# A change to a kernel

A Trainium2 kernel in raw Bass. Each change is traced through the code before it is run; then its result is given, and at the end why.

## The inputs

From the reference program:

~~~python
kernel_name = 'mk_xattn_ffn_d2_seqx_r4_af35d9'
~~~

The reference program's inputs, by name, type and shape:

~~~text
x: float32 [1, 2048, 256]
ctx_1024: float32 [1, 1601, 256]
mask_Bx1x1xS2_ff1: float32 [1, 1, 1, 1601]
mask_BxS2_bf0: bool [1, 1601]
L0_xattn_wq: float32 [256, 256]
L0_xattn_bq: float32 [256]
L0_xattn_wk: float32 [256, 256]
L0_xattn_bk: float32 [256]
L0_xattn_wv: float32 [256, 256]
L0_xattn_bv: float32 [256]
L0_xattn_wo: float32 [256, 256]
L0_xattn_bo: float32 [256]
L0_ffn_g_shared: float32 [256]
L0_ffn_W1_s: float32 [2, 256, 1024]
L0_ffn_b1_s: float32 [2, 1024]
L0_ffn_W2_s: float32 [2, 1024, 256]
L0_ffn_b2_s: float32 [2, 256]
L0_ffn_g_routed: float32 [256]
L0_ffn_W1_r: float32 [8, 256, 1024]
L0_ffn_b1_r: float32 [8, 1024]
L0_ffn_W2_r: float32 [8, 1024, 256]
L0_ffn_b2_r: float32 [8, 256]
L0_ffn_centroids: float32 [256, 8]
L1_xattn_Wq: float32 [256, 256]
L1_xattn_bq: float32 [256]
L1_xattn_Wk: float32 [256, 256]
L1_xattn_bk: float32 [256]
L1_xattn_Wv: float32 [256, 256]
L1_xattn_bv: float32 [256]
L1_xattn_Wo: float32 [256, 256]
L1_xattn_bo: float32 [256]
L1_ffn_theta: float32 [256, 256]
L1_ffn_phi: float32 [256, 256]
L1_ffn_theta_noise: float32 [256, 256]
L1_ffn_phi_noise: float32 [256, 256]
~~~

## The kernel

This version passes the check below. Parts that the changes do not touch are left out, as marked.

~~~python
import concourse.bass as bass
from concourse import mybir
from contextlib import ExitStack
F32 = mybir.dt.float32
BF16 = mybir.dt.bfloat16
F16 = mybir.dt.float16
U8 = mybir.dt.uint8
ALU = mybir.AluOpType
ACT = mybir.ActivationFunctionType
AX = mybir.AxisListType
P = 128
S = 2048
KV = 1601
D = 256
DH = D // P
H = 16
HD = D // H
NT = S // P
KT = (KV + P - 1) // P
KLAST = KV - (KT - 1) * P
CH = 512
NC = S // CH
TPC = CH // P
GROUP = 32
QH = P // GROUP
NQ = H // QH
UNITS = NC * NQ
PARTS = 2
PRODUCTS = ((0, 0), (0, 1), (1, 0))
HALF = P // 2
BLOCK_HEADS = P // HD
E_S, E_R = 2, 8
# ... lines 33 to 35 left out
KCH = [(n, min(CH, KV - n)) for n in range(0, KV, CH)]
BCH = [(n, CH) for n in range(0, KV - CH, CH)] + [(KV - 66, 66)]
# ... lines 38 to 40 left out
MASK_ROW = SHIFT_ROW + PARTS
STACK = MASK_ROW + PARTS
WSCALE = 64.0
# ... lines 44 to 48 left out
PIECE = DH * HID // 2
HPIECE = PIECE // 2
# ... lines 51 to 62 left out
FIRST_CUT = [sum(CUTS_OF[:u]) for u in range(UNITS + 1)]
# ... lines 64 to 69 left out
FILLS = 14
WARM = 24
# ... lines 72 to 87 stand in the diff
def m_of(t):
    return KLAST if t == KT - 1 else P
def side_pieces(layer):
    order = []
    for c in range(NC + 1):
        done, ahead = c >= 1, c + 1 < NC
        turns = [("turn", c + 1, 0), ("turn", c + 1, 1)] if ahead else []
# ... lines 95 to 105 stand in the diff
    for b in range(2):
        for j in range(QH):
            eng.dma_start(wo[GROUP * j + HD * b:GROUP * j + HD * (b + 1), :, :],
                          w.wo.rearrange("(i b j r) n -> b j r i n", i=DH, b=2, j=QH)[b, j]).then_inc(wo_loaded, 16)
    with nc.allow_non_contiguous_dma("a bias per row of values"):
        for b in range(2):
            for j in range(QH):
                eng.dma_start(bvp[GROUP * j + HD * b:GROUP * j + HD * (b + 1), :],
                              w.bv.rearrange("(i b j r) -> b j r i", i=DH, b=2, j=QH)[b, j]).then_inc(bv_loaded, 16)
def attention(nc, g, layer):
    w = g.attn[layer]
    first = layer == 0
    at = side_pieces(layer)
    with ExitStack() as es:
        sb = lambda name, shape, dt: es.enter_context(nc.sbuf_tensor(f"{name}_{layer}", shape, dt))
        sem = lambda name: nc.alloc_semaphore(name=f"{name}_{layer}")
        kraw = sb("kst", [P, H // 2, KV + 1], F32)
        kst = kraw[:].bitcast(F16)
        v = sb("v", [P, KT, NQ, QH, GROUP], F32)
        prob = sb("prob", [P, P_RING, QH, CH], F32)
# ... lines 126 to 154 left out
        flags = sb("flags", [1, 4], F32)
        warm = sb("warm", [1, 2], F32)
# ... lines 157 to 162 stand in the diff
            logit = sb("logit", [P, TPC, 2 * E_R], F32)
            more = sb("more", [P, 2 * CH], F32)
        qst = g.zone[:].bitcast(F16).rearrange("p (b i s) -> p b i s", b=Q_RING, i=2)[:, :, :, 0:CH]
        flat_prob = prob[:].rearrange("p b j s -> p (b j s)")
        ctx = flat_prob[:, 0:KT * D].rearrange("p (t d) -> p t d", d=D)
        wk = flat_prob[:, KT * D:KT * D + 2 * D].rearrange("p (c n) -> p c n", c=DH)
        wv = flat_prob[:, KT * D + 2 * D:KT * D + 4 * D].rearrange("p (c n) -> p c n", c=DH)
# ... lines 170 to 172 left out
        if not first:
            wk, wv, wq = (g.pre[:, n:n + 2 * D].rearrange("p (c n) -> p c n", c=DH) for n in (0, 2 * D, 9 * D))
# ... lines 175 to 185 left out
        osum = late[:, 2 * CH:3 * CH]
# ... lines 187 to 189 left out
        if first:
            piece = [late[:, 6 * CH:7 * CH], late[:, 7 * CH:8 * CH], more[:, 0:CH]]
# ... lines 192 to 196 left out
        else:
            power = late[:, 6 * CH:14 * CH].rearrange("p (t d) -> p t d", d=D)
            back0 = qraw[:].rearrange("p o r (n d) -> p (o r n) d", d=D)
            home = [back0] + [kraw[:, :, KV // 2 + 2 + c * D:KV // 2 + 2 + (c + 1) * D] for c in range(NC - 1)]
            back = g.ctxT[:].rearrange("p h k -> p (h k)")[:, 0:GATHERS * D].rearrange("p (n d) -> p n d", d=D)
        banks = g.banks
# ... lines 203 to 208 stand in the diff
        slow_score = [banks[:, 4 * i:4 * i + 4, :].rearrange("p b s -> p (b s)") for i in range(2)]
        tailbank = [score[0][:, 0, :], score[0][:, 1, :], score[1][:, 0, :], score[1][:, 1, :]]
        x_loaded = [sem(f"x_loaded{c}") for c in range(NC)]
# ... lines 212 to 214 left out
        prepared, sel_ready, v_cleared, mask_step, maskt_ready, heads_ready = (
            sem(n) for n in ("prepared", "sel_ready", "v_cleared", "mask_step", "maskt_ready", "heads_ready"))
        mask_stored, shift_stored, b_loaded, q_stored = (sem(n) for n in ("mask_stored", "shift_stored", "b_loaded", "q_stored"))
        shifts_loaded, m_shifted = sem("shifts_loaded"), sem("m_shifted")
        k_loaded = [sem(f"k_loaded{q}") for q in range(NQ)]
        q_loaded = [sem(f"q_loaded{b}") for b in range(Q_RING)]
        turned, untangled, projected, high_ready, k_split = (
            sem(n) for n in ("turned", "untangled", "projected", "high_ready", "k_split"))
        brow_ready, a_done, a_ready, product_ready, normed, sized = (
            sem(n) for n in ("brow_ready", "a_done", "a_ready", "product_ready", "normed", "sized"))
        widest_ready, flag_step, v_projected, v_ready = (
            sem(n) for n in ("widest_ready", "flag_step", "v_projected", "v_ready"))
# ... lines 227 to 232 stand in the diff
        side_done, side_free = sem("side_done"), sem("side_free")
        bo_added, ostat_step, ovar_ready, pool_step, orstd_ready, oscale_step = (
# ... lines 235 to 248 left out
        else:
# ... lines 250 to 253 left out
            tail_step, tail_high, squared = (sem(n) for n in ("tail_step", "tail_high", "squared"))
# ... lines 255 to 260 left out
        bounds = [("y", o, n) for o in range(DH) for n in range(len(BCH))]
# ... lines 262 to 267 left out
        NCT = DH * len(KCH) if first else 0
# ... lines 269 to 271 left out
        def lanes_of(a, s):
            return slice(HALF * a + s, HALF * a + SHIFT_ROW, len(K_STACK))
        def stack_rows(dram, part, quad, k0, k1):
            o, half = quad // 2, quad % 2
            rows = dram[part, o * P:(o + 1) * P, k0:k1]
            return rows.rearrange("(r t i a) k -> t a r i k", r=HD, t=2, a=2)[half]
# ... lines 278 to 284 stand in the diff
        def packed(c, i):
            return scratch[:] if i == 0 and c % 2 else hpk[:, i, :]
        def loads_of(u):
            b, n = u % Q_RING, u // Q_RING
            return Q_FIRST[b] + Q_LOADS * n if b < NQ else Q_LOADS * (n + 1)
        def sides_before(u):
            return sum(unit_of(*name) < u for name in at)
# ... lines 292 to 296 left out
        def beside(b):
            return v[:].rearrange("p t (i b) j n -> p t b i j n", b=2)[:, :, b, :, :, HD * (1 - b):HD * (2 - b)]
# ... lines 299 to 321 left out
        def _(sp):
# ... lines 323 to 330 left out
            def load_queries(u):
# ... lines 332 to 334 left out
                for s, part in enumerate(Q_STACK):
                    rows = stack_rows(g.q_dram, part, quad, c * CH, (c + 1) * CH)
                    for a in range(2):
                        sp.dma_start(qst[lanes_of(a, s), b, :, :], rows[a]).then_inc(q_loaded[b], 16)
            def load_shifts(u):
                b, c, quad = u % Q_RING, u // NQ, u % NQ
                rows = g.shift_dram[:, quad * QH:(quad + 1) * QH, c * CH:(c + 1) * CH].rearrange("p (i a) k -> a p i k", a=2)
                for a in range(2):
                    sp.dma_start(qst[HALF * a + SHIFT_ROW:HALF * a + STACK, b, :, :], rows[a]).then_inc(q_loaded[b], 16)
            def load_cut(k):
                e, q, half = piece_of(k)
                if q < DH:
                    src = g.w1_of(e)[q * P:(q + 1) * P, half * HPIECE:(half + 1) * HPIECE]
# ... lines 348 to 540 left out
        def _(pool):
            def clear_values():
# ... lines 543 to 553 stand in the diff
                nc.gpsimd.affine_select(out=g.ident[:], in_=g.ident[:], compare_op=ALU.not_equal, fill=1.0,
                                        base=0, pattern=[[-1, P]], channel_multiplier=1).then_inc(prepared, 1)
# ... lines 556 to 558 left out
                nc.gpsimd.affine_select(out=g.lane[:], in_=g.lane[:], compare_op=ALU.is_ge, fill=0.0, base=0,
                                        pattern=[[-GROUP, QH]], channel_multiplier=1).then_inc(sel_ready, 1)
                pool.wait_ge(sel_ready, 3)
                nc.gpsimd.affine_select(out=g.lane[:], in_=g.lane[:], compare_op=ALU.is_ge, fill=0.0, base=HD - 1,
                                        pattern=[[GROUP, QH]], channel_multiplier=-1).then_inc(sel_ready, 1)
# ... lines 564 to 678 left out
        def _(act):
# ... lines 680 to 687 left out
            def untangle_context(n):
                act.wait_ge(turned, n + 1)
                n0, wd = KCH[n // DH]
                nc.scalar.activation(g.ctxT[:, n % DH, n0:n0 + wd], turn[n % 2][:, 0:wd], ACT.Copy).then_inc(untangled, 1)
            def high_weights():
                loaded(wq_loaded, 32)
                nc.scalar.activation(wqp[:, 0], wq, ACT.Copy, scale=QSCALE).then_inc(wq_high, 1)
            def untangle_queries():
                for h in range(DH):
                    act.wait_ge(turned, NCT + h + 1)
                    nc.scalar.activation(xpT[:, 0, h, :], turn[h], ACT.Copy).then_inc(turn_high, 1)
            def high_part(kind, o, n):
                if job[kind, o, n] >= done_before:
                    act.wait_ge(projected, job[kind, o, n] + 1 - done_before)
                if kind == "k":
                    n0, wd = KCH[n]
                    dst, bias = kparts[:, o, 0, n0:n0 + wd], bqk[:, 1, o:o + 1]
                else:
                    wd = CH
                    dst, bias = qparts[:, o, 0, :], bqk[:, 0, o:o + 1]
                nc.scalar.activation(dst, pj[job[kind, o, n] % 3][:, 0:wd], ACT.Identity, bias=bias).then_inc(high_ready, 1)
# ... lines 709 to 719 stand in the diff
            loaded(b_loaded, 32)
            for n in range(len(KCH)):
# ... lines 722 to 729 left out
            def table_of_exponentials():
                nc.scalar.activation(warm[0:1, 0:1], bqk[0:1, 0, 0:1], ACT.Exp, scale=0.0)
            if first:
                act.wait_ge(k_split, len(KCH))
                load_keys(act, 0, range(2, len(K_STACK)))
# ... lines 735 to 741 stand in the diff
                    if t == KT - V_LATE:
                        table_of_exponentials()
                    values(t)
            else:
                for n in range(len(KCH)):
                    high_part("k", 1, n)
# ... lines 748 to 754 stand in the diff
                for t in range(V_BEFORE, V_BETWEEN):
                    values(t)
                for o in range(DH):
                    high_part("q", o, 0)
                act.wait_ge(q_split, 1)
                for s in range(len(Q_STACK)):
# ... lines 761 to 775 stand in the diff
                for k in range(EARLY * HT):
                    act.wait_ge(early_hidden, k + 1)
                    if k >= HB:
                        act.wait_ge(early_split, k - HB + 1)
                    for dst in (g.hid[:, k % HB, :], g.hh[:, k // HT, k % HT, :]):
                        nc.scalar.activation(dst, banks[:, HB + k % HB, :], ACT.Gelu, bias=g.b1[:, 0, k % HT:k % HT + 1],
                                             scale=1.0 / WSCALE).then_inc(early_gelu, 1)
            if not first:
                def root(a, b):
                    act.wait_ge(power_ready, b)
                    nc.scalar.activation(power[:, a:b, :], power[:, a:b, :], ACT.Sqrt, scale=1.0 / WSCALE ** 2).then_inc(rooted, 1)
# ... lines 787 to 801 left out
        def _(dve):
# ... lines 803 to 848 left out
            def low_part(kind, o, n):
                dve.wait_ge(high_ready, high[kind, o, n] + 1)
                if kind == "k":
                    n0, wd = KCH[n]
# ... lines 853 to 858 left out
            def bound_product(o, n):
                n0, wd = BCH[n]
# ... lines 861 to 875 left out
            if first:
# ... lines 877 to 886 left out
                nc.vector.tensor_scalar(g.lanes[:, 1:2], g.lanes[:, 0:1], -1.0, 1.0, ALU.mult, ALU.add).then_inc(prepared, 1)
                query_statistics(0)
            def mask_parts():
# ... lines 890 to 894 left out
                nc.vector.scalar_tensor_tensor(maskt[:], maskt[:], -1.0, maskt[:], ALU.mult, ALU.max).then_inc(mask_step, 1)
                dve.wait_ge(mask_step, 4)
                nc.vector.reduce_max(sizes[0:KT, 2:3], maskt[:], AX.X).then_inc(sized, 1)
            def bound_matrix():
                if first:
                    dve.wait_ge(heads_ready, 3)
                dve.wait_ge(a_done, 1)
# ... lines 902 to 907 stand in the diff
                for n in range(len(KCH)):
# ... lines 909 to 912 left out
                    low_part("k", 1, n)
# ... lines 914 to 921 stand in the diff
                for n in range(len(KCH)):
# ... lines 923 to 926 left out
                bound_matrix()
# ... lines 928 to 933 stand in the diff
                combine_tile(3)
# ... lines 935 to 1003 left out
            def take(name, c, i):
                dve.wait_ge(side_done, at[name, c, i] + 1)
                return side_bank(name, c, i)
            def invert_sums(sums, into, b, signal, n):
                blocks = sums.shape[1] // GROUP
                by_query = into.rearrange("p (n r) -> p n r", r=GROUP)
                nc.vector.transpose(into, sums).then_inc(signal, 1)
                dve.wait_ge(signal, n + 1)
                nc.vector.reciprocal(inverse[:, 0:blocks], by_query[:, :, HD * (1 - b)]).then_inc(signal, 1)
# ... lines 1013 to 1023 stand in the diff
                invert_sums(osum, spread, b, chain_step, 4 * u)
                nc.vector.scalar_tensor_tensor(osum if b else packed(c, i), osum, g.lanes[:, b:b + 1], spread,
                                               ALU.mult, ALU.mult).then_inc(chain_step, 1)
                dve.wait_ge(chain_step, 4 * u + 4)
                if b:
                    if u == 1:
                        dve.wait_ge(bv_loaded, 16 * 2 * QH)
                    nc.vector.scalar_tensor_tensor(packed(c, i), packed(c, i), bvp[:, i:i + 1], osum, ALU.add, ALU.add).then_inc(hpk_done, 1)
                    dve.wait_ge(hpk_done, 2 * c + i + 1)
            def cut(k):
                e, q, _ = piece_of(k)
                i = k % C_RING
                scale = gains[:, e // E_R, q:q + 1] if q < DH else WSCALE
# ... lines 1037 to 1060 left out
            def split_query(c, o):
                bank = take("query", c, o)
# ... lines 1063 to 1069 left out
            def add_projection(c, i):
                bank = take("out", c, i)
# ... lines 1072 to 1084 left out
            def out_normalise(c):
# ... lines 1086 to 1092 left out
                scale = oscale if first else orstd
# ... lines 1094 to 1102 left out
            def take_turned(c, h):
                bank = take("xturn", c, h)
# ... lines 1105 to 1109 left out
            def take_logits(c):
                bank = take("logit", c, 0)
# ... lines 1112 to 1118 left out
            def take_wave(c, i):
                bank = take("wave", c, i)
# ... lines 1121 to 1139 left out
            if first:
# ... lines 1141 to 1149 left out
                nc.vector.scalar_tensor_tensor(centp[:, :, 0, E_R:2 * E_R], g.cent[:], WSCALE, centp[:, :, 0, 0:E_R],
                                               ALU.mult, ALU.subtract).then_inc(cent_step, 1)
            for u in range(UNITS):
# ... lines 1153 to 1158 stand in the diff
                        query_statistics(c + 1)
# ... lines 1160 to 1165 stand in the diff
                    cuts(u, 1, 4)
                    if done:
                        add_projection(c - 1, 0)
                    cuts(u, 4, CUTS)
                if first and q == 1:
                    cuts(u, 0, 1)
                    if done:
# ... lines 1173 to 1191 left out
                if first and q == 3:
# ... lines 1193 to 1195 left out
                    if done:
# ... lines 1197 to 1199 left out
                if not first and q == 0:
                    if u == 0:
# ... lines 1202 to 1207 stand in the diff
                    if done and c + 2 < NC:
                        query_statistics(c + 2)
                    if done:
                        add_projection(c - 1, 0)
                if not first and q == 1:
                    if done:
# ... lines 1214 to 1221 left out
                if not first and q == 2:
# ... lines 1223 to 1229 left out
                    if done:
# ... lines 1231 to 1233 left out
                    if done and c + 2 < NC:
                        normalise(c + 2)
                if not first and q == 3:
                    if done:
# ... lines 1238 to 1248 stand in the diff
                    done += 1
                    invert_sums(osum[:, cols], spread[:, cols], 1, tail_step, done + 1)
                    nc.vector.scalar_tensor_tensor(osum[:, cols], osum[:, cols], g.lanes[:, 1:2], spread[:, cols],
                                                   ALU.mult, ALU.mult).then_inc(tail_step, 1)
                    dve.wait_ge(tail_step, done + 5)
                    done += 5
                    nc.vector.scalar_tensor_tensor(hpk[:, 1, cols], hpk[:, 1, cols], bvp[:, 1:2], osum[:, cols], ALU.add, ALU.add).then_inc(hpk_done, 1)
            def last_waves():
                for i in range(TPC):
                    n = (NC - 1) * TPC + i
                    dve.wait_ge(squared, i + 1)
                    nc.vector.tensor_tensor(power[:, n, :], square[i % 2][:, 0:D], square[i % 2][:, D:2 * D], ALU.add).then_inc(power_ready, 1)
# ... lines 1261 to 1297 left out
            split_early(3 * HB + 1, EARLY * HT)
        @block.tensor
        def _(pe):
            def turn_x():
                pe.wait_ge(xn_ready, TPC)
                if first:
                    pe.wait_ge(untangled, NCT)
                for h in range(DH):
                    for i in range(TPC):
                        last = nc.tensor.transpose(turn[h][:, i * P:(i + 1) * P], xn[:, i, h * P:(h + 1) * P], g.ident[:])
                    last.then_inc(turned, 1)
            def turn_ctx(n):
                pe.wait_ge(ctx_loaded[n // DH], 16)
                if n >= 2:
                    pe.wait_ge(untangled, n - 1)
                n0, wd = KCH[n // DH]
                for i in range((wd + P - 1) // P):
                    t = n0 // P + i
                    m = m_of(t)
                    last = nc.tensor.transpose(turn[n % 2][:, i * P:i * P + m], ctx[0:m, t, n % DH * P:(n % DH + 1) * P], g.ident[0:m, 0:m])
# ... lines 1318 to 1329 left out
            def project_keys(o, n):
                n0, wd = KCH[n]
                bank = claim(("k", o, n))
# ... lines 1333 to 1344 left out
            def bound_matrix():
                pe.wait_ge(wq_loaded if first else g.pre_loaded, 32 if first else PRE_LOADS)
                pe.wait_ge(brow_ready, 1)
                for o in range(DH):
                    cols = slice(o * P, (o + 1) * P)
# ... lines 1350 to 1353 left out
            def bound(o, n):
                n0, wd = BCH[n]
                bank = claim(("y", o, n))
# ... lines 1357 to 1366 left out
            if first:
                pe.wait_ge(prepared, 2)
# ... lines 1369 to 1373 left out
            for n in range(done_before, len(KCH)):
                if first:
# ... lines 1376 to 1378 left out
                    pe.wait_ge(untangled, DH * (n + 1))
                project_keys(0, n)
            if first:
                turn_x()
# ... lines 1383 to 1395 stand in the diff
                for o in range(DH):
                    project_queries(o)
                pe.wait_ge(a_ready, 1)
# ... lines 1399 to 1404 stand in the diff
                    if i:
                        norm(i - 1)
                    for t in rest[i * len(rest) // len(bounds):(i + 1) * len(rest) // len(bounds)]:
                        project_values(t)
                norm(len(bounds) - 1)
                for t in range(KT - V_LATE, KT):
# ... lines 1411 to 1416 stand in the diff
                pe.wait_ge(high_ready, high["k", DH - 1, len(KCH) - 1] + 1)
# ... lines 1418 to 1431 left out
                pe.wait_ge(untangled, DH)
# ... lines 1433 to 1440 left out
            if first:
                first_products()
            else:
                later_products()
            with safe_is_off(pe):
                pe.wait_ge(v_ready, KT)
                with pe.Fori(1, NC) as c:
                    pe.wait_ge(m_xn, c * TPC)
# ... lines 1449 to 1458 left out
                with pe.Fori(0, H) as h:
                    with pe.Fori(0, NC) as c:
                        pe.wait_ge(m_loaded, h * (16 * M_LOADS) + 16 * M_LOADS)
                        pe.wait_ge(m_qloaded, h * (16 * M_QLOADS * NC) + c * (16 * M_QLOADS) + 16 * M_QLOADS)
                        for i in range(TPC):
                            pe.wait_ge(m_topped, h * NT + c * TPC + (i + 1))
                            for n0, wd in KCH:
                                last = nc.tensor.matmul(slow_score[i % 2][:, n0:n0 + wd], slow_qst[0:STACK, i * P:(i + 1) * P],
                                                        slow_kst[0:STACK, n0:n0 + wd], start=True, stop=True)
                            last.then_inc(m_scored, 1)
# ... lines 1469 to 1501 stand in the diff
                u, n = unit_of(name, c, i), at[name, c, i]
                if u < UNITS:
                    if u:
                        pe.wait_ge(out_read, u)
                    if n >= 2:
                        pe.wait_ge(side_free, n - 1)
                else:
                    pe.wait_ge(exp_done, UNITS * PAIRS)
                    pe.wait_ge(side_free, n - len(tailbank) + 1)
                return side_bank(name, c, i)
            def project_out(c, i, n, k):
                if n == 0 and k == 0:
                    begin("out", c, i)
                    if c == 0 and i == 0:
                        pe.wait_ge(wo_loaded, 16 * 2 * QH)
                    pe.wait_ge(hpk_done, 2 * (c + 1) + (i if c == NC - 1 and not first else 0))
                bank = side_bank("out", c, i)
# ... lines 1519 to 1522 left out
            def turn_tokens(name, c, h, source):
                bank = begin(name, c, h)
# ... lines 1525 to 1534 left out
            def logits(c):
                bank = begin("logit", c, 0)
# ... lines 1537 to 1544 left out
            def wave(c, i, h):
# ... lines 1546 to 1549 left out
                    last = nc.tensor.matmul(side_bank("wave", c, i), xpT[:, b, h, i * P:(i + 1) * P], g.wave[:, a, h, :],
                                            start=(h == 0 and k == 0), stop=(h == DH - 1 and k == len(PRODUCTS) - 1))
# ... lines 1552 to 1554 left out
            def plan(c, q):
                ahead, done = c + 1 < NC, c >= 1
                turns = [("turn", c + 1, 0), ("turn", c + 1, 1)] if ahead else []
                outs = [("out", c - 1, i, n, k) for i in range(DH) for n in range(2) for k in range(DH)] if done else []
                asked = [("query", c + 1, o, k) for o in range(DH) for k in range(DH)] if ahead else []
                back = [("xturn", c - 1, 0), ("xturn", c - 1, 1)] if done else []
                waves = [("wave", c - 1, i, h) for i in range(TPC) for h in range(DH)] if done and not first else []
                logit = [("logit", c - 1)] if done and first else []
                if first:
                    pieces = (outs[0:4], outs[4:8] + turns, asked[0:2] + back, asked[2:4] + logit)[q]
                else:
                    pieces = (turns + outs[0:4], outs[4:8] + asked[0:2], asked[2:4] + back + waves[0:2], waves[2:8])[q]
                times = SIDES_AT[layer][q]
                if not first and not done:
# ... lines 1569 to 1576 stand in the diff
                    turn_tokens(name, c, at_piece[0], xn)
                if name == "out":
                    project_out(c, *at_piece)
                if name == "query":
                    query(c, *at_piece)
                if name == "xturn":
                    if at_piece[0] == 0:
                        pe.wait_ge(on_ready, TPC * (c + 1))
                    turn_tokens(name, c, at_piece[0], on)
                if name == "logit":
                    logits(c)
                if name == "wave":
                    wave(c, *at_piece)
            for G in range(S_RING):
                scores(G)
            pe.wait_ge(v_ready, KT)
# ... lines 1593 to 1604 stand in the diff
            outputs(UNITS - 1, KT - 1)
            def hidden_ahead(a, b):
                for k in range(a, b if first else a):
                    if k == 0:
                        pe.wait_ge(exp_done, UNITS * PAIRS)
                        pe.wait_ge(side_free, sides_before(UNITS))
# ... lines 1611 to 1613 left out
                    if k == 2:
                        pe.wait_ge(out_read, UNITS)
# ... lines 1616 to 1652 left out
def experts(nc, g):
    UNITS = E_S * NC
# ... lines 1655 to 1663 left out
    with ExitStack() as es:
        sb = lambda name, shape, dt: es.enter_context(nc.sbuf_tensor(f"{name}_d", shape, dt))
        sem = lambda name: es.enter_context(nc.semaphore(f"{name}_d"))
# ... lines 1667 to 1670 left out
        turns = sb("turns", [P, DH, 2, D], F32)
        xs = sb("xs", [P, SUB, 2 * D], F16)
        before = sb("before", [P, (g.pre_at - nc.sbuf_base) // 4], F32)
        kept = sb("kept", [P, 11 * D], F32)
        rows = sb("rows", [P, NT, 2, D], F16)
        lower = sb("lower", [P, E_R, E_R], F32)
        earlier = sb("earlier", [P, P], F32)
# ... lines 1678 to 1713 left out
        exp_done, sines_ready, sines_split = sem("exp_done"), sem("sines_ready"), sem("sines_split")
# ... lines 1715 to 2083 left out
def program(nc, a, out):
# ... lines 2085 to 2091 left out
        w.wq, w.wk, w.wv, w.wo = (a[f"L{layer}_xattn_{n}"] for n in names)
# ... lines 2093 to 2099 left out
    g.k_dram = nc.dram_tensor("k_parts", [PARTS, D, KV], F16).ap()
    g.q_dram = nc.dram_tensor("q_parts", [PARTS, D, S], F16).ap()
    g.shift_dram = nc.dram_tensor("shift_parts", [2 * PARTS, H, S], F16).ap()
    g.mask_dram = nc.dram_tensor("mask_parts", [2 * PARTS, KV], F16).ap()
    g.w_dram = nc.dram_tensor("weight_parts", [NE, 4, P, 2 * PIECE], F16).ap()
# ... lines 2105 to 2111 left out
        sb = lambda name, shape, dt: es.enter_context(nc.sbuf_tensor(name, shape, dt))
# ... lines 2113 to 2117 left out
        g.banks = es.enter_context(nc.psum_tensor("banks", [P, BANKS, CH], F32))
# ... lines 2119 to 2124 left out
        g.lanes = sb("lanes", [P, 2], F32)
# ... lines 2126 to 2128 left out
        g.ctxT = sb("ctxT", [P, DH, KV], F32)
# ... lines 2130 to 2137 left out
        wide, pairs = 4 * 2 * PIECE * 2, (H // 2 - 2) * (KV + 1) * 4 - PARTS * DH * 2 * D * 2
# ... lines 2139 to 2149 left out
        g.wave = sb("wave", [P, PARTS, DH, 2 * D], F16)
# ... lines 2151 to 2181 left out
~~~

## The check

Each version is built for the chip and then run in the instruction-level simulator with its race detector on. The run must end, and the outputs must be finite and agree with the reference within bounds. A version can fail by a data race, a semaphore race, a deadlock, NaN or inf, wrong values, a read of memory that it has not written, or a refusal by the build. The simulator fills memory that was never written with NaN and refuses most reads of bytes that still belong to an earlier tile.

## Change 1, to the kernel above

~~~diff
--- before.py
+++ after.py
@@ -72,16 +72,18 @@
 LN_EPS = 1e-5
 RMS_EPS = float(2.0 ** -23)
 ROUND = 1.5 * 2.0 ** 23
-PAIRS = 2 * KT
+PAIRS = 2 * (KT - 1) + 1
+PACKED = PAIRS - 1
 S_RING = 2
 BANKS = 8
 P_RING = 3
 Q_RING = 5
 GATHERS = 2 * TPC
 FIRST_GATHERS = 2
-SIDES_AT = [((6, 7, 9, 10), (2, 3, 5, 6, 8, 9), (2, 4, 6, 8), (2, 4, 6)),
-            ((2, 4, 6, 7, 9, 10), (2, 4, 5, 7, 9, 10), (2, 4, 6, 8, 10, 11), (2, 4, 5, 7, 8, 10))]
-LATE_AT = ((), (7, 9), (2, 4, 6, 8), ())
+LAST_AT = 2
+SIDES_AT = [((6, 7, 9, 10), (3, 4, 6, 7, 9, 10), (3, 5, 7, 9), (4, 6, 8)),
+            ((3, 5, 7, 8, 10, 11), (3, 5, 6, 8, 10, 11), (3, 5, 7, 8, 10, 11), (3, 5, 6, 8, 9, 11))]
+LATE_AT = ((), (7, 9), (3, 5, 7, 9), ())
 TWO_PI = 6.283185307179586
 class Core:
     pass
@@ -95,11 +97,16 @@
         outs = [("out", c - 1, 0), ("out", c - 1, 1)] if done else []
         asked = [("query", c + 1, 0), ("query", c + 1, 1)] if ahead else []
         back = [("xturn", c - 1, 0), ("xturn", c - 1, 1)] if done else []
+        lasts = [[("last", c, q)] if c < NC else [] for q in range(NQ)]
+        waves = [("wave", c - 1, i) for i in range(TPC)] if done else []
         if layer == 0:
-            order += outs + turns + asked[:1] + back + asked[1:] + ([("logit", c - 1, 0)] if done else [])
+            order += lasts[0] + outs[:1] + lasts[1] + outs[1:] + turns + lasts[2] + asked[:1] + back
+            order += lasts[3] + asked[1:] + ([("logit", c - 1, 0)] if done else [])
+        elif c == 0:
+            order += lasts[0] + lasts[1] + turns + lasts[2] + asked + lasts[3]
         else:
-            order += turns + outs if c >= 1 else outs + turns
-            order += asked + back + ([("wave", c - 1, i) for i in range(TPC)] if done else [])
+            order += lasts[0] + turns + outs[:1] + lasts[1] + outs[1:] + asked[:1]
+            order += lasts[2] + asked[1:] + back + waves[:1] + lasts[3] + waves[1:]
     return {name: n for n, name in enumerate(order)}
 def load_projection(nc, eng, w, wo, bo, bvp, wo_loaded, bo_loaded, bv_loaded):
     eng.dma_start(bo[:], w.bo.rearrange("(a n) -> a n", a=1).broadcast_to([P, D])).then_inc(bo_loaded, 16)
@@ -157,6 +164,8 @@
         top = sb("top", [P, 2, NT], F32)
         topparts = sb("topparts", [P, PARTS, NT], F16)
         inverse = sb("inverse", [P, CH // GROUP], F32)
+        lastexp = sb("lastexp", [P, CH // GROUP], F32)
+        vlast = sb("vlast", [P, DH, 2], F32)
         if first:
             gains = sb("gains", [P, 2, DH], F32)
             centp = sb("centp", [P, DH, 2, 2 * E_R], F16)
@@ -203,6 +212,7 @@
         score = [banks[:, 2 * i:2 * i + 2, :] for i in range(S_RING)]
         outp = [banks[:, 2 * S_RING + 2 * i:2 * S_RING + 2 * i + 2, :] for i in range(2)]
         project = [banks[:, BANKS - 2 + i, :] for i in range(2)]
+        lastp = project[0][:, D:D + 2 * DH].rearrange("p (i b) -> p i b", i=DH)
         turn = [score[0][:, 0, :], score[0][:, 1, :]]
         pj = [banks[:, 2 + i, :] for i in range(3)]
         nrm = banks[:, 5, :]
@@ -227,6 +237,8 @@
         stat_step, var_ready, rstd_ready, xn_ready, q_split = (
             sem(n) for n in ("stat_step", "var_ready", "rstd_ready", "xn_ready", "q_split"))
         scores_done, exp_done, pv_done = sem("scores_done"), sem("exp_done"), sem("pv_done")
+        last_projected, last_ready, last_exp, last_spread = (
+            sem(n) for n in ("last_projected", "last_ready", "last_exp", "last_spread"))
         wo_loaded, bv_loaded, bo_loaded = ((sem("wo_loaded"), sem("bv_loaded"), sem("bo_loaded")) if first
                                            else (g.wo_loaded, g.bv_loaded, g.bo_loaded))
         half_read, out_read, chain_step, hpk_done = sem("half_read"), sem("out_read"), sem("chain_step"), sem("hpk_done")
@@ -278,7 +290,13 @@
         def unit_of(name, c, i):
             return {"out": NQ * (c + 1) + i, "turn": NQ * (c - 1) + (first or c == 1), "query": NQ * (c - 1) + (2 if c == 1 and not first else 1 + i + first),
                     "xturn": NQ * (c + 1) + 2,
-                    "logit": NQ * (c + 1) + 3, "wave": NQ * (c + 1) + 2 + min(i, 1)}[name]
+                    "logit": NQ * (c + 1) + 3, "wave": NQ * (c + 1) + 2 + min(i, 1), "last": NQ * c + i}[name]
+        def packed_half(j):
+            return j % 2 if j < 2 else 1 - j % 2
+        def last_tile(a, j):
+            return KT - 1 if a == packed_half(j) else KT - 2
+        def exps_before(u, t):
+            return PAIRS * u + 2 * t
         def side_bank(name, c, i):
             u = unit_of(name, c, i)
             return outp[(u + 1) % 2][:, at[name, c, i] % 2, :] if u < UNITS else tailbank[at[name, c, i] % len(tailbank)]
@@ -543,11 +561,6 @@
                 for b in range(2):
                     nc.gpsimd.memset(beside(b), 1.0).then_inc(v_cleared, 1)
                 pool.wait_ge(v_cleared, 2)
-                nc.gpsimd.memset(v[HALF:P, KT - 1], 0.0).then_inc(v_cleared, 1)
-                for b in range(2):
-                    pool.wait_ge(v_cleared, 3 + b)
-                    nc.gpsimd.memset(beside(b)[HALF:KLAST, KT - 1:KT], 1.0).then_inc(v_cleared, 1)
-                pool.wait_ge(v_cleared, 5)
             if first:
                 nc.gpsimd.memset(g.ident[:], 0.0).then_inc(prepared, 1)
                 pool.wait_ge(prepared, 1)
@@ -709,11 +722,10 @@
             def loaded(signal, count):
                 act.wait_ge(signal if first else g.pre_loaded, count if first else PRE_LOADS)
             def values(t):
-                m = m_of(t)
                 act.wait_ge(v_projected, t + 1)
                 for b in range(2):
-                    src = project[t % 2][0:m, 0:D].rearrange("p (i b j r) -> p b i j r", i=2, b=2, j=QH)[:, b]
-                    dst = v[0:m, t, :, :, :].rearrange("p (i b) j n -> p b i j n", b=2)[:, b, :, :, HD * b:HD * (b + 1)]
+                    src = project[t % 2][:, 0:D].rearrange("p (i b j r) -> p b i j r", i=2, b=2, j=QH)[:, b]
+                    dst = v[:, t, :, :, :].rearrange("p (i b) j n -> p b i j n", b=2)[:, b, :, :, HD * b:HD * (b + 1)]
                     ins = nc.scalar.activation(dst, src, ACT.Copy)
                     if b:
                         ins.then_inc(v_ready, 1)
@@ -735,7 +747,7 @@
                 untangle_queries()
                 for n in range(len(KCH)):
                     high_part("k", 1, n)
-                act.wait_ge(v_cleared, 5)
+                act.wait_ge(v_cleared, 2)
                 for o in range(DH):
                     high_part("q", o, 0)
                 for t in range(V_MORE[layer], KT):
@@ -748,7 +760,7 @@
                 act.wait_ge(k_split, len(KCH))
                 load_keys(act, 0, range(2, len(K_STACK)))
                 table_of_exponentials()
-                act.wait_ge(v_cleared, 5)
+                act.wait_ge(v_cleared, 2)
                 for t in range(V_BEFORE):
                     values(t)
                 untangle_queries()
@@ -761,15 +773,21 @@
                     load_first_queries(act, 0, s, range(2, QH))
                 for t in range(V_BETWEEN, KT):
                     values(t)
+            def last_exponentials(u):
+                act.wait_ge(side_free, at["last", u // NQ, u % NQ] + 1)
+                nc.scalar.activation(lastexp[:], osum.rearrange("p (n r) -> p n r", r=GROUP)[:, :, 0], ACT.Exp, scale=0.25).then_inc(last_exp, 1)
             act.wait_ge(v_ready, KT)
             for u in range(UNITS):
                 for n in range(PAIRS):
-                    G, t, m = u * PAIRS + n, u * KT + n // 2, m_of(n // 2)
+                    G, t = u * PAIRS + n, u * KT + n // 2
                     act.wait_ge(scores_done, G + 1)
                     if n % 2 == 0 and t >= P_RING:
                         act.wait_ge(pv_done, t - P_RING + 1)
-                    nc.scalar.activation(prob[0:m, t % P_RING, 2 * (n % 2):2 * (n % 2) + 2, :],
-                                         score[G % S_RING][0:m, :, :], ACT.Exp, scale=0.25).then_inc(exp_done, 1)
+                    nc.scalar.activation(prob[:, t % P_RING, 2 * (n % 2):2 * (n % 2) + 2, :],
+                                         score[G % S_RING], ACT.Exp, scale=0.25).then_inc(exp_done, 1)
+                    if u and n == 0:
+                        last_exponentials(u - 1)
+            last_exponentials(UNITS - 1)
             if first:
                 act.wait_ge(g.b1_loaded, 16)
                 nc.scalar.activation(g.b1[0:1, 1, 0:1], g.b1[0:1, 0, 0:1], ACT.Gelu)
@@ -902,6 +920,14 @@
                 nc.vector.reduce_max(sizes[:, 3:4], nrm[:, 0:D], AX.X).then_inc(sized, 1)
                 nc.vector.tensor_tensor(amat[:], nrm[:, 0:D].rearrange("p (o n) -> p o n", o=DH),
                                         g.ownhead[:].unsqueeze(1).broadcast_to([P, DH, P]), ALU.mult).then_inc(a_ready, 1)
+            def last_values():
+                dve.wait_ge(last_projected, 1)
+                if first:
+                    dve.wait_ge(prepared, 4)
+                for i in range(DH):
+                    for b in range(2):
+                        nc.vector.scalar_tensor_tensor(vlast[:, i, b:b + 1], lastp[:, i, b:b + 1], g.lanes[:, b:b + 1], g.lanes[:, 1 - b:2 - b],
+                                                       ALU.mult, ALU.add).then_inc(last_ready, 1)
             def first_preparations():
                 mask_parts()
                 normalise(0)
@@ -914,8 +940,10 @@
                 bound_matrix()
                 for name in queries:
                     low_part(*name)
-                for _, o, n in bounds:
+                for i, (_, o, n) in enumerate(bounds):
                     bound_product(o, n)
+                    if i == 2:
+                        last_values()
                     if n == len(BCH) - 1:
                         largest(o)
             def later_preparations():
@@ -928,6 +956,7 @@
                 combine_tile(0)
                 split_weights()
                 combine_tile(1)
+                last_values()
                 combine_tile(2)
                 for n in range(2):
                     bound_product(0, n)
@@ -1013,11 +1042,20 @@
                 dve.wait_ge(signal, n + 2)
                 nc.vector.transpose(into, inverse[:, 0:blocks].unsqueeze(2).broadcast_to([P, blocks, GROUP])).then_inc(signal, 1)
                 dve.wait_ge(signal, n + 3)
+            def take_last(u):
+                bank = take("last", u // NQ, u % NQ)
+                nc.vector.transpose(osum, bank).then_inc(side_free, 1)
+            def spread_last(u):
+                dve.wait_ge(last_exp, u + 1)
+                nc.vector.transpose(osum, lastexp[:].unsqueeze(2).broadcast_to([P, CH // GROUP, GROUP])).then_inc(last_spread, 1)
+                dve.wait_ge(last_spread, u + 1)
             def finish(u):
                 c, q = u // NQ, u % NQ
                 i, b = q // 2, q % 2
+                spread_last(u)
                 dve.wait_ge(pv_done, KT * (u + 1))
-                nc.vector.tensor_copy(osum, outp[u % 2][:, 0, :]).then_inc(half_read, 1)
+                nc.vector.scalar_tensor_tensor(osum, osum, vlast[:, i, b:b + 1], outp[u % 2][:, 0, :],
+                                               ALU.mult, ALU.add).then_inc(half_read, 1)
                 dve.wait_ge(half_read, u + 1)
                 nc.vector.tensor_tensor(osum, osum, outp[u % 2][:, 1, :], ALU.add).then_inc(out_read, 1)
                 dve.wait_ge(out_read, u + 1)
@@ -1153,6 +1191,7 @@
                 c, q = u // NQ, u % NQ
                 if u:
                     finish(u - 1)
+                    take_last(u)
                 ahead, done = c + 1 < NC, c >= 1
                 if first and q == 0:
                     if ahead:
@@ -1160,6 +1199,7 @@
                     if u == 0:
                         normalise(c + 1)
                         claim_late()
+                        take_last(0)
                     cuts(u, 0, 1)
                     if ahead and u:
                         normalise(c + 1)
@@ -1202,6 +1242,7 @@
                         query_statistics(c + 1)
                         normalise(c + 1)
                         claim_late()
+                        take_last(0)
                     if done and ahead:
                         untangle(c + 1, 0)
                         untangle(c + 1, 1)
@@ -1238,11 +1279,13 @@
                         for i in range(1, TPC):
                             take_wave(c - 1, i)
             def finish_halves():
+                spread_last(UNITS - 1)
                 dve.wait_ge(pv_done, KT * UNITS)
                 done = 0
                 for i in range(2):
                     cols = slice(i * D, (i + 1) * D)
-                    nc.vector.tensor_copy(osum[:, cols], outp[(UNITS - 1) % 2][:, 0, cols]).then_inc(tail_step, 1)
+                    nc.vector.scalar_tensor_tensor(osum[:, cols], osum[:, cols], vlast[:, 1, 1:2], outp[(UNITS - 1) % 2][:, 0, cols],
+                                                   ALU.mult, ALU.add).then_inc(tail_step, 1)
                     dve.wait_ge(tail_step, done + 1)
                     nc.vector.tensor_tensor(osum[:, cols], osum[:, cols], outp[(UNITS - 1) % 2][:, 1, cols], ALU.add).then_inc(tail_step, 1)
                     dve.wait_ge(tail_step, done + 2)
@@ -1383,13 +1426,27 @@
             for n in range(len(KCH)):
                 project_keys(1, n)
             def project_values(t):
-                m = m_of(t)
                 if t >= 2:
                     pe.wait_ge(v_ready, t - 1)
                 for h in range(DH):
-                    last = nc.tensor.matmul(project[t % 2][0:m, 0:D], g.ctxT[:, h, t * P:t * P + m], wv[:, h, :],
-                                            start=(h == 0), stop=(h == DH - 1))
+                    if t < KT - 1:
+                        last = nc.tensor.matmul(project[t % 2][:, 0:D], g.ctxT[:, h, t * P:(t + 1) * P], wv[:, h, :],
+                                                start=(h == 0), stop=(h == DH - 1))
+                    else:
+                        for a in range(2):
+                            last = nc.tensor.matmul(project[t % 2][HALF * a:HALF * (a + 1), 0:D], g.ctxT[:, h, t * P:t * P + HALF], wv[:, h, :],
+                                                    start=(h == 0), stop=(h == DH - 1), tile_position=(0, HALF * a))
                 last.then_inc(v_projected, 1)
+            def project_last_value():
+                for i in range(DH):
+                    for b in range(2):
+                        for j in range(QH):
+                            n0 = i * P + b * HALF + (j - b) * HD
+                            for c in range(DH):
+                                last = nc.tensor.matmul(lastp[GROUP * j:GROUP * (j + 1), i, b:b + 1], wv[:, c, n0:n0 + GROUP],
+                                                        g.ctxT[:, c, KV - 1:KV], start=(c == 0), stop=(c == DH - 1),
+                                                        tile_position=(0, GROUP * j))
+                last.then_inc(last_projected, 1)
             def first_products():
                 pe.wait_ge(untangled, NCT + DH)
                 pe.wait_ge(wq_split, 1)
@@ -1399,6 +1456,7 @@
                 pe.wait_ge(high_ready, high["k", DH - 1, len(KCH) - 1] + 1)
                 pe.wait_ge(heads_ready, 3)
                 pe.wait_ge(wv_loaded, 16)
+                project_last_value()
                 rest = range(V_MORE[layer], KT - V_LATE)
                 for i, (_, o, n) in enumerate(bounds):
                     bound(o, n)
@@ -1411,6 +1469,7 @@
                     project_values(t)
             def later_products():
                 half = len(BCH)
+                project_last_value()
                 for t in range(2):
                     project_values(t)
                 pe.wait_ge(a_ready, 1)
@@ -1469,33 +1528,55 @@
                 pe.wait_ge(m_shifted, 16 * 2 * NQ)
             def scores(G):
                 u, n = G // PAIRS, G % PAIRS
-                q, t, m = u % NQ, n // 2, m_of(n // 2)
+                q, t = u % NQ, n // 2
                 if G >= S_RING:
                     pe.wait_ge(exp_done, G - S_RING + 1)
                 if n == 0:
                     pe.wait_ge(q_loaded[u % Q_RING], 16 * loads_of(u))
                     if u < NQ:
                         pe.wait_ge(k_loaded[q], 16 * K_LOADS)
-                for j in range(0, m, GROUP):
-                    wide = min(GROUP, m - j)
-                    for a in range(2):
-                        stack = slice(HALF * a, HALF * a + STACK)
-                        last = nc.tensor.matmul(score[G % S_RING][j:j + wide, a, :], kst[stack, 2 * q + n % 2, t * P + j:t * P + j + wide],
-                                                qst[stack, u % Q_RING, n % 2, :], start=True, stop=True,
-                                                tile_position=(HALF * a, j))
+                if n < PACKED:
+                    for j in range(0, P, GROUP):
+                        for a in range(2):
+                            stack = slice(HALF * a, HALF * a + STACK)
+                            last = nc.tensor.matmul(score[G % S_RING][j:j + GROUP, a, :], kst[stack, 2 * q + n % 2, t * P + j:t * P + j + GROUP],
+                                                    qst[stack, u % Q_RING, n % 2, :], start=True, stop=True,
+                                                    tile_position=(HALF * a, j))
+                else:
+                    for k in range(0, HALF, GROUP):
+                        for j in range(QH):
+                            a, i = j % 2, j // 2
+                            stack, row = slice(HALF * a, HALF * a + STACK), HALF * packed_half(j) + k
+                            last = nc.tensor.matmul(score[G % S_RING][row:row + GROUP, i, :], kst[stack, 2 * q + i, t * P + k:t * P + k + GROUP],
+                                                    qst[stack, u % Q_RING, i, :], start=True, stop=True,
+                                                    tile_position=(HALF * a, row))
                 last.then_inc(scores_done, 1)
+            def last_scores(c, q):
+                u = NQ * c + q
+                bank = begin("last", c, q)
+                if u == 0:
+                    pe.wait_ge(last_ready, 2 * DH)
+                for j in range(QH):
+                    a, i = j % 2, j // 2
+                    stack = slice(HALF * a, HALF * a + STACK)
+                    last = nc.tensor.matmul(bank[GROUP * j:GROUP * (j + 1), :], kst[stack, 2 * q + i, KV - 1:KV].broadcast_to([STACK, GROUP]),
+                                            qst[stack, u % Q_RING, i, :], start=True, stop=True, tile_position=(HALF * a, GROUP * j))
+                last.then_inc(side_done, 1)
             def outputs(u, t):
                 if t == 0:
                     if u >= 2:
                         pe.wait_ge(out_read, u - 1)
                     if sides_before(u):
                         pe.wait_ge(side_free, sides_before(u))
-                pe.wait_ge(exp_done, 2 * (u * KT + t) + 2)
+                pe.wait_ge(exp_done, exps_before(u, t) + (2 if t < KT - 1 else 1))
                 for a in range(2):
                     rows = slice(HALF * a, HALF * (a + 1))
                     for j in range(QH):
+                        if t == KT - 1 and a != packed_half(j):
+                            continue
                         last = nc.tensor.matmul(outp[u % 2][GROUP * j:GROUP * (j + 1), a, :], v[rows, t, u % NQ, j, :],
-                                                prob[rows, (u * KT + t) % P_RING, j, :], start=(t == 0), stop=(t == KT - 1),
+                                                prob[rows, (u * KT + t) % P_RING, j if t < KT - 1 else j // 2, :],
+                                                start=(t == 0), stop=(t == last_tile(a, j)),
                                                 tile_position=(HALF * a, GROUP * j))
                 last.then_inc(pv_done, 1)
             def begin(name, c, i):
@@ -1569,8 +1650,10 @@
                     pieces, times = ([], turns, asked, [])[q], LATE_AT[q]
                 elif not done or q == 0:
                     times = times[len(times) - len(pieces):]
-                return {t: piece for t, piece in zip(times, pieces)}
+                return {LAST_AT: ("last", c, q), **{t: piece for t, piece in zip(times, pieces)}}
             def side(name, c, *at_piece):
+                if name == "last":
+                    last_scores(c, *at_piece)
                 if name == "turn":
                     if at_piece[0] == 0:
                         pe.wait_ge(xn_ready, TPC * (c + 1))
@@ -1593,12 +1676,12 @@
             for u in range(UNITS):
                 pieces = plan(u // NQ, u % NQ)
                 for t in range(KT):
-                    G = 2 * (u * KT + t) + S_RING
+                    G = exps_before(u, t) + S_RING
                     if G < UNITS * PAIRS:
                         scores(G)
                     if u or t:
                         outputs((u * KT + t - 1) // KT, (t - 1) % KT)
-                    if G + 1 < UNITS * PAIRS:
+                    if t < KT - 1 and G + 1 < UNITS * PAIRS:
                         scores(G + 1)
                     if t in pieces:
                         side(*pieces[t])
~~~

### Trace

1. The diff, hunk by hunk.
- Constants: `PAIRS` 26 to 25, `PACKED`=24, `LAST_AT`=2, new side times.
- `side_pieces`: adds `last`.
- Buffers: `lastexp` [128,16], `vlast` [128,2,2]. View `lastp`: four columns, 256 to 259, of `project[0]` (bank 6).
- Four semaphores; `unit_of` for `last`; `packed_half`, `last_tile`, `exps_before`.
- Pool: three memsets of the last value tile removed, with the `v_cleared` waits on 3, 4 and 5.
- ACT: `values` on all rows, `v_cleared` 5 to 2, exponentials on 128 rows, `last_exponentials`.
- DVE: `last_values`, `take_last`, `spread_last`, changed `finish` and `finish_halves`.
- PE: tile 12 projected twice, `project_last_value`, packed scores, `last_scores`, `outputs`, the plan and the main loop.

2. Shapes. KV=1601 gives KT=13 and KLAST=65, so tile 12 has 64 keys plus key 1600. For t=12, `project_values` uses the same 64 columns of `ctxT` for rows 0-63 and 64-127. Both use K=128 at column tiles 0 and 64, so no second row tile appears. `values(12)` then writes all 128 rows, and the two `beside` memsets supply ones in all rows. The count `v_cleared`=2 matches what remains on Pool.

3. Packed scores, n=24. j=0: a=0, i=0, row 0. j=1: a=1, i=0, row 64. j=2: a=0, i=1, row 64. j=3: a=1, i=1, row 0. With k=32 all 128 rows of both banks are written.
Do two row tiles meet in a bank? In bank i=0, row tile 0 writes quadrants 0 and 1, and row tile 64 writes 2 and 3. The Trainium skill's PSUM page measured the collision for one bank × quadrant, which is avoided, though it also quotes the stricter bank-wide wording for row tiles. In `last_scores` the four j write four different quadrants of one bank, so the same caution applies. No same-quadrant overlap follows.

4. Exponentials to outputs. ACT writes slots 0:2, that is i=0,1; `outputs` reads slot `j // 2` in the half `packed_half(j)`, where that j's scores lie. Its wait is 25u+24+1, met by that very activation. Half a of j stops at tile 12 only where it is packed and at 11 otherwise, matching the `continue`.

5. Main loop. Unit u issues 25u+2t+2 for t=0..12, and the next for t<12: t=11 gives 25u+24 and 25u+25, t=12 gives 25u+26, and the next unit starts at 25u+27. No gap or repeat. At t=12 the score waits `exp_done` 25u+25; the exponential n=24 waits `pv_done` 13u+10, met by `outputs(u, 9)`. No cycle.

6. Side order. Layer 0, c=1: last0, out0; last1, out1, turns; last2, query0, xturns; last3, query1, logit. The plan gives 4, 6, 4 and 3 pieces after t=2, in that order and with enough times. Layer 1, c=1: each unit has six pieces, in the order last0, turns, out0; last1, out1, query0; last2, query1, xturns, wave0; last3, waves. Chunk 0 of layer 1 uses `LATE_AT` with turns in unit 1 and queries in unit 2, as in the new order. DVE calls `take_last(u)` before the unit's other printed takes.

7. Could the new handshakes deadlock? `last_scores` of unit u waits `out_read` u, hence `finish(u-1)`, hence `last_exp` u. ACT reaches `last_exponentials(u-1)` after the first exponential of unit u, whose scores are issued before t=2, and its `side_free` comes from `take_last(u-1)`. `outputs(u-1, 12)` is issued at t=0 of unit u. The chain closes without a cycle.

8. `osum` and `lastexp`. `take_last` writes `osum`; ACT waits `at["last"]+1`; DVE overwrites only after `last_exp`. ACT rewrites `lastexp` after `take_last(u+1)`, which follows `finish(u)` and its `last_spread` wait. The block transpose puts query 32n+r of head j in row 32j+r, column 32n, and the second transpose restores the query order. Whether another name aliases `osum` during a unit is left out.

9. Value of key 1600. b=0: n0 = 128i+16j, rows 0-15 are the head. b=1: n0 = 128i+64+16(j-1), rows 16-31 are the head. The largest end is 128+64+32+32=256, within D. `lanes` zeroes the other rows and adds ones for the denominator. Each accumulation pair finishes before the next start in its quadrant. In `finish` only `outp` is a PSUM input. `vlast` is complete before `finish`: side 0 waits `last_ready` 4, and DVE waits that side.

10. Who else touches bank 6 while `lastp` is read? The read is
`nc.vector.scalar_tensor_tensor(vlast[:, i, b:b + 1], lastp[:, i, b:b + 1], ...)` after `dve.wait_ge(last_projected, 1)`.
In `later_products` PE runs `project_last_value()` and then at once `for t in range(2): project_values(t)`. `project_values(0)` has no wait (`if t >= 2`) and writes `project[0][:, 0:D]`, bank 6, all four quadrants. Nothing in PE's stream waits `last_ready` until `last_scores` of u=0. The columns differ (0-255 against 256-259), so no byte is overwritten, and `start` clears bits but not data.

11. Does another semaphore order the pair? DVE reaches `last_values` after `combine_tile(1)`. That places it after some earlier work but does not make `project_values(0)` wait for it. Tiles 2, 4 and so on write bank 6 when ACT's `v_ready` reaches t-1, which contains no DVE term. ACT also reads `project[0]` in `values(t)`, again unordered with this DVE read. `a_ready` comes before the bounds, but tiles 0 and 1 come before that wait. Nothing orders `project_values(0)` against the DVE read.

12. Layer 0 has the same form. DVE reads after bound product i=2; PE interleaves `project_values` with the eight bounds, gated by `v_ready`. The value of `V_MORE` is left out, so which tile meets the read is open, but the tiles between the bounds include even ones if the span exceeds one tile. Disjoint columns give no protection: the PSUM page states that a TensorE write and a VectorE read in one bank × quadrant collide even at disjoint columns, and need a semaphore by bank × quadrant.

13. Remaining places. The score banks, `outp` and the side banks keep one owner per bank through `exp_done`, `out_read` and `side_free`. `last_scores` in bank 6 waits `last_ready`. `finish_halves` has the same increments of `tail_step`. The SBUF growth is small and its total cannot be formed. The slow path and its use of tile 12 are left out.

14. Weighing. Arithmetic, counts and orders close. The one access left open is the read of `lastp` in bank 6 against the value projections and ACT's reads of that bank. The forecast is a PSUM bank conflict reported as a data race. The doubt is that the bytes are disjoint, so a check by bytes alone would let the version pass with right values.

Verdict before the run: it fails with a data race (chance of passing: 45 in 100).

### Result

The version failed with a data race.

~~~text
PsumBankConflict: PSUM bank conflict (core 0): DVE READ(banks) and the earlier PE WRITE(banks) both use PSUM bank 6, partitions 0-31, and nothing orders them: the earlier instruction is PE instruction #135 and engine DVE is only synchronized with PE instructions through #132.
Prior Instruction I-3685 :  PE Matmult out=[dt.float32@banks_set+3072:[[4096, 128], [1, 256]]] in=[dt.float32@prob_0_set+4096:[[6144, 128], [1, 256]], dt.float32@ctxT_set+1857:[[3202, 128], [1, 128]]] start_tensor_calc=False stop_tensor_calc=True tile_size=(128, 128) tile_position=(0, 0)  update:S[v_projected_0]++1
Current Instruction I-2190 : DVE TensorScalarPtr wait:S[prepared_0]>=4 out=[dt.float32@vlast_0_set:[[4, 128], [1, 1]]] in=[dt.float32@banks_set+3328:[[4096, 128], [1, 1]], dt.float32@lanes_set:[[2, 128], [1, 1]], dt.float32@lanes_set+1:[[2, 128], [1, 1]]] op0=AluOpType.mult reverse0=False op1=AluOpType.add reverse1=False apply_transpose=False is_tensor_scalar_addr=False is_scalar_tensor_tensor=True is_tensor_tensor_scan=False negate_second_output=False  update:S[last_ready_0]++1
~~~

## Trying a fix

Step 12 found it. Offset 1857 is 1601 + 256, so PE #135 is `project_values(2)` of layer 0, while DVE is synchronized only through #132. `last_values` must run before any tile, with PE waiting for `last_ready`; step 10 holds likewise for layer 1.

~~~diff
--- before.py
+++ after.py
@@ -941,8 +941,7 @@
                 for name in queries:
                     low_part(*name)
-                for i, (_, o, n) in enumerate(bounds):
+                last_values()
+                for _, o, n in bounds:
                     bound_product(o, n)
-                    if i == 2:
-                        last_values()
                     if n == len(BCH) - 1:
                         largest(o)
@@ -954,8 +953,8 @@
                     low_part("k", 1, n)
                 bound_matrix()
+                last_values()
                 combine_tile(0)
                 split_weights()
                 combine_tile(1)
-                last_values()
                 combine_tile(2)
                 for n in range(2):
@@ -1448,4 +1447,5 @@
                                                         tile_position=(0, GROUP * j))
                 last.then_inc(last_projected, 1)
+                pe.wait_ge(last_ready, 2 * DH)
             def first_products():
                 pe.wait_ge(untangled, NCT + DH)
~~~

All four DVE reads now finish before PE issues a value tile, and ACT reads bank 6 only after `v_projected`, so both conflicts close in both layers. In layer 0, moving the reads ahead of the bound products keeps DVE from waiting on bounds that PE issues only after its wait for `last_ready`. The risks are a hidden dependency in left-out preparations that closes a cycle, and a later fault in the packed tile or side banks that the first stop hid. Chance of passing: 77 in 100.

The patched version passed the check.

The run confirms that the wait after `project_last_value()` and the earlier `last_values()` pass in both layers together; no hunk was tested alone, and the patched version was not run on a chip. The patch cures the fault. It gives up the overlap of PE's next work, bounds and odd tiles included, with the four reads; in layer 1, tiles 0 and 1 now also wait for DVE's `bound_matrix()`, which runs before the reads. "must run before any tile" is too strong: odd tiles write `project[1]`, bank 7. The forecast on DVE's waits rests on left-out lines.

## Why change 1 failed

The rule that decides the case is on the Trainium skill's PSUM page: a TensorE write and a VectorE read in one bank × quadrant need an order between them, whatever the columns. Before the change DVE did not read `lastp`; for the value projections, `v_projected` and `v_ready` ordered PE's writes and ACT's reads of bank 6.

A chip would be harmed where the two accesses overlap in time: the page measures `PSUM_COLLISION`, status 1004 and wrong reads.

The trace in hindsight. The trace's forecast was right. Step 12 decided it: layer 0, an even tile, disjoint columns, one bank × quadrant. Steps 10 and 11 led with layer 1, where `project_values(0)` follows `project_last_value()` without a wait; the run stopped in layer 0 and did not reach a report on that pair, and the patched version orders it with the same wait. Step 11's clause that `v_ready` "contains no DVE term" says more than the printed lines support for layer 1: ACT waits `k_split` before its first `values` and `q_split` before the last ones, and the lines that raise these are left out. The pair of `project_values(0)` and the DVE read does not depend on that clause. The result settles step 14's doubt: between two engines in PSUM the check goes by bank × quadrant, not by bytes. Step 12 left `V_MORE` open and step 8 left aliases of `osum` open; the patched version passed, so neither brought a second fault in this check.

To carry over. When a small result is placed in unused columns of a PSUM bank, list every later TensorE write and every other engine's access to that bank × quadrant, and find the wait that orders each against the new read; disjoint columns order nothing.
